# A change to a kernel

A Trainium2 kernel in raw Bass. Each change is traced through the code before it is run; then its result is given, and at the end why.

## The inputs

From the reference program:

~~~python
kernel_name = 'mk_adaln_d4_jaxref_r8_b0dc43'
~~~

The reference program's inputs, by name, type and shape:

~~~text
L0_attn_x: float32 [16, 256, 128]
L0_attn_w_qkv: float32 [128, 384]
L0_attn_w_out: float32 [128, 128]
L0_attn_bandha_gate: float32 [16, 8]
L0_ffn_gate_w: float32 [64, 128]
L0_ffn_gate_bias: float32 [64]
L0_ffn_w_gate: float32 [64, 128, 64]
L0_ffn_w_up: float32 [64, 128, 64]
L0_ffn_w_down: float32 [64, 64, 128]
L0_c: float32 [16, 128]
L0_wmod: float32 [128, 768]
L1_attn_Wq: float32 [128, 256]
L1_attn_Wk: float32 [128, 256]
L1_attn_Wv: float32 [128, 256]
L1_attn_Wo: float32 [256, 128]
L1_attn_lambda_q1: float32 [16, 8]
L1_attn_lambda_k1: float32 [16, 8]
L1_attn_lambda_q2: float32 [16, 8]
L1_attn_lambda_k2: float32 [16, 8]
L1_attn_rms_scale: float32 [16]
L1_ffn_Wfc_s: float32 [128, 512]
L1_ffn_bfc_s: float32 [512]
L1_ffn_Wproj_s: float32 [512, 128]
L1_ffn_bproj_s: float32 [128]
L1_ffn_Wr: float32 [128, 8]
L1_ffn_Wfc: float32 [8, 128, 512]
L1_ffn_bfc: float32 [8, 512]
L1_ffn_Wproj: float32 [8, 512, 128]
L1_ffn_bproj: float32 [8, 128]
L1_c: float32 [16, 128]
L1_wmod: float32 [128, 768]
L2_attn_Wq: float32 [128, 128]
L2_attn_bq: float32 [128]
L2_attn_Wk: float32 [8, 128]
L2_attn_Wv: float32 [8, 128]
L2_attn_bv: float32 [8]
L2_attn_Wo: float32 [128, 128]
L2_attn_bo: float32 [128]
L2_ffn_g1: float32 [128]
L2_ffn_g2: float32 [128]
L2_ffn_wq: float32 [128, 128]
L2_ffn_wk: float32 [128, 32]
L2_ffn_wv: float32 [128, 32]
L2_ffn_wo: float32 [128, 128]
L2_ffn_gate: float32 [128, 4]
L2_ffn_w1: float32 [4, 128, 384]
L2_ffn_w2: float32 [4, 384, 128]
L2_ffn_w3: float32 [4, 128, 384]
L2_c: float32 [16, 128]
L2_wmod: float32 [128, 768]
L3_attn_ln1_w: float32 [128]
L3_attn_ln1_b: float32 [128]
L3_attn_wq: float32 [128, 128]
L3_attn_bq: float32 [128]
L3_attn_wk: float32 [128, 128]
L3_attn_bk: float32 [128]
L3_attn_wv: float32 [128, 128]
L3_attn_bv: float32 [128]
L3_attn_wo: float32 [128, 128]
L3_attn_bo: float32 [128]
L3_attn_ln2_w: float32 [128]
L3_attn_ln2_b: float32 [128]
L3_attn_fc_w: float32 [128, 512]
L3_attn_fc_b: float32 [512]
L3_attn_proj_w: float32 [512, 128]
L3_attn_proj_b: float32 [128]
L3_ffn_w_router: float32 [8, 128]
L3_ffn_w1: float32 [8, 128, 176]
L3_ffn_w2: float32 [8, 176, 128]
L3_ffn_w3: float32 [8, 128, 176]
L3_c: float32 [16, 128]
L3_wmod: float32 [128, 768]
~~~

## The kernel

This version passes the check below. Parts that the changes do not touch are left out, as marked.

~~~python
from contextlib import ExitStack
import numpy as np
import concourse.bass as bass
from concourse import mybir
P = 128
F32 = mybir.dt.float32
BF16 = mybir.dt.bfloat16
ALU = mybir.AluOpType
ACT = mybir.ActivationFunctionType
AX = mybir.AxisListType.X
NB, T, D = 16, 256, 128
NTOK = NB * T
HD = 8
NEG = -1.0e30
# ... lines 15 to 23 stand in the diff
    c = np.zeros((P, C_END), np.float32)
    i = np.arange(P)
    c[:, C_ID:C_ID + P] = np.eye(P)
    c[:, C_MEAN:C_MEAN + P] = 1.0 / D
    c[:, C_TRI:C_TRI + P] = (i[:, None] < i[None, :])
    freq = (1.0 / 10000.0 ** (np.arange(0, HD, 2, dtype=np.float32) / HD)).astype(np.float32)
    ang = (np.arange(T, dtype=np.float32)[None, :] * freq[:, None]).astype(np.float32)
    cos, sin = np.cos(ang), np.sin(ang)
    for r in range(P):
        d = r // 16 % HD
        c[r, C_COS:C_COS + T] = cos[d % 4]
# ... lines 35 to 50 stand in the diff
    u = ((u + 0x7FFF + ((u >> 16) & 1)) >> 16).astype(np.uint16)
    return np.ascontiguousarray(u).view(np.float32)
class Chip:
    def __init__(self, nc, ctx, ins):
        self.nc, self.ctx, self.ins = nc, ctx, ins
        self.sems, self.free = {}, []
        self.XT = self.sb("XT", [P, NTOK])
        self.HT = self.sb("HT", [P, NTOK])
        self.CST = self.sb("CST", [P, C_END])
        self.MOD = self.sb("MOD", [P, 4, 6, NB])
        self.HALF = self.sb("HALF", [P, 64])
        self.ONES = self.sb("ONES", [P, P])
        self.counts = {k: 0 for k in ("in", "act", "step", "run", "pos", "val", "t", "hi", "res", "mid", "lo", "z", "tm")}
        self.bank = [ctx.enter_context(nc.psum_tensor(f"bank{i}", [P, 512], F32)) for i in range(8)]
        self.ID = self.CST[:, C_ID:C_ID + P]
        self.MEAN = self.CST[:, C_MEAN:C_MEAN + P]
    def sb(self, name, shape, dt=F32, ctx=None):
        return (ctx or self.ctx).enter_context(self.nc.sbuf_tensor(name, shape, dt))
    def sem(self, name):
        if name not in self.sems:
            self.sems[name] = self.ctx.enter_context(self.nc.semaphore(name))
        return self.sems[name]
def start_phase(c, x_in):
    nc, b = c.nc, c.bank
    G = 4
    NG = NTOK // (G * P)
    with ExitStack() as ctx:
# ... lines 78 to 80 left out
        SG = c.sb("SGm", [P, 4, 2, NB], ctx=ctx)
# ... lines 82 to 90 left out
        def _(sp):
            sp.dma_start(c.CST[:, :], c.ins["consts"]).then_inc(const_in, 16)
            for g in range(NG):
                sp.dma_start(XS[:, g, :, :], xv[:, g * G:(g + 1) * G, :]).then_inc(x_landed[g], 16)
        @block.scalar
        def _(act):
            for l in range(4):
                act.dma_start(CT[:, l, :], c.ins[f"cT{l}"]).then_inc(mod_in, 16)
                act.dma_start(WM[:, l, :], c.ins[f"wmod{l}"]).then_inc(mod_in, 16)
# ... lines 100 to 141 left out
def end_phase(c, out):
# ... lines 143 to 146 left out
    with ExitStack() as ctx:
# ... lines 148 to 165 left out
        def _(sp):
            for g in range(NG):
                sp.wait_ge(o_copied, g + 1)
                sp.dma_start(ov[:, g * G:(g + 1) * G, :], XS[:, g, :, :]).then_inc(o_out, 16)
            sp.wait_ge(o_out, 16 * NG)
class Signal:
    def __init__(self, sem):
        self.sem, self.base, self.per = sem, 0, 1
    def value(self, b, k=None):
        return b * self.per + (self.base + (self.per if k is None else k))
def after(eng, signal, b, k=None):
    value = signal.value(b, k)
    if not isinstance(value, int) or value > 0:
        eng.wait_ge(signal.sem, value)
def signals(c, **per):
    found = []
    for name, n in per.items():
        s = c.free.pop() if c.free else Signal(c.sem(name))
        s.per = n
        found.append(s)
    return found
def close(c, found, n=NB):
    for s in found:
        s.base += n * s.per
    c.free.extend(reversed(found))
def attention_phase(c, cfg):
    nc, bank = c.nc, c.bank
    NH, HK, HV, VW = cfg["NH"], cfg["HK"], cfg["HV"], cfg["VW"]
    causal, rope, diff = cfg["causal"], cfg.get("rope"), cfg.get("diff")
    centered, eps = cfg["centered"], cfg["eps"]
    R = NH // 16
    KR = HD * min(HK, 16)
    QK = 2 if rope else R
    U = NH // 16
    DF = int(bool(diff))
    PK = 2 if VW == 8 else 1
    NU = NH // 4
    NS = NU // PK
    SV = HV if PK == 1 or HV == 16 else 2 * HV
    KROWS = P if causal else FREE
    R2 = cfg["CW"] // P
    OW = VW + 1
    kof = lambda h: h * HK // NH
    vof = lambda h: h * HV // NH
    vslot = lambda h: vof(h) if PK == 1 else (h ^ 1 if HV == 16 else 2 * vof(h) + 1 - h % 2)
    head = lambda p: p if PK == 1 else p // 8 * 8 + 2 * (p % 4) + p // 4 % 2
    NC = 3 * P if causal else 4 * P
    SCALE = float(HD) ** -0.5
    l = cfg["layer"]
    SRC, DST = cfg["src"], cfg["dst"]
    with ExitStack() as ctx:
        sb = lambda name, shape, dt=F32: c.sb(cfg["name"] + name, shape, dt, ctx)
        QH = sb("QH", [KROWS, 3, NH, T], BF16)
        KH = sb("KH", [KROWS, 3, HK, T], BF16)
        VX = sb("VX", [P, 3, 2 * SV // PK, 2 * PK, 16])
        PR = sb("PR", [P, 8, NC])
        XC, SQ, XN, H = (sb(n, [P, T]) for n in ("XC", "SQ", "XN", "H"))
        VE, RS, DG = sb("VE", [P, 2]), sb("RS", [P, 2]), sb("DG", [P, 2, P])
        QKF = sb("QKF", [P, 2, T])
        RES = sb("RES", [P, 2, T])
        SPL = sb("SPL", [P, R, 3, 2, T], BF16)
        NM3 = sb("NM3", [P, NH, 3])
# ... lines 228 to 233 stand in the diff
        CTT = sb("CTT", [P, R2, T])
        TMP = sb("TMP", [P, T])
        WQ = sb("WQ", [P, (2 if rope else 1) * R * P])
        WK = sb("WK", [P, (2 if rope else 1) * (R * P if HK > 1 else HD)])
        WV = sb("WV", [P, SV * VW])
        WO = sb("WO", [P, R2, D])
        COL = sb("COL", [P, 4])
        if cfg.get("bv"):
            BV = sb("BV", [P, SV * VW])
        if cfg.get("gate"):
            HM, OH, SG, SGM, GATE = sb("HM", [P, P]), sb("OH", [P, T]), sb("SG", [P, 1]), sb("SGM", [P, P]), sb("GATE", [P, T])
        if diff:
            CX2 = sb("CX2", [P, 2, 4, VW])
            LQ = sb("LQ", [P, 4, 16, HD])
            LS, LE, NLAM = sb("LS", [P, 2, 16]), sb("LE", [P, 2, 16]), sb("NLAM", [P, 16])
            CSQ = sb("CSQ", [P, 2, 16, VW])
            CM, CR = sb("CM", [P, 2, 16]), sb("CR", [P, 2, 16])
        w_in, zeroed, vx_ones, sg_ready, sgm_ready, gate_mm, gate_ready, ls_ready, le_ready, lam_ready = (
# ... lines 252 to 258 stand in the diff
                    v_ready=1, v_copied=1, s_ready=NH, s_used=NH, nmq_ready=2 * int(causal), mt_ready=1, mhi_ready=1, mlo_ready=1, m_sent=16 * 2,
                    st_ready=NH, p_ready=NH, pv_done=NU, ct_ready=NS, t_ready=NS, rc_ready=NS, cx_ready=NS,
                    dif_ready=2 * NS * DF, csq_ready=DF, cm_ready=2 * DF, cr_ready=DF, cxn_ready=DF,
                    ctt_ready=1, ctt_copied=1, o_ready=1, tmp_ready=1, x_updated=1)
        (mean_ready, xc_ready, sq_ready, var_ready, ve_ready, rs_ready, dg_ready, bc_ready, xn_ready, h_ready, qk_ready,
         qk_copied, half_ready, rope_ready, hi_ready, res_ready, mid_ready, lo_ready, parts_sent_0, parts_sent_1,
         v_ready, v_copied, s_ready, s_used, nmq_ready, mt_ready, mhi_ready, mlo_ready, m_sent, st_ready, p_ready, pv_done, ct_ready, t_ready, rc_ready,
         cx_ready, dif_ready, csq_ready, cm_ready, cr_ready, cxn_ready, ctt_ready, ctt_copied,
         o_ready, tmp_ready, x_updated) = S
        parts_sent = (parts_sent_0, parts_sent_1)[:R]
        f_ready = rope_ready if rope else qk_copied
        loads = [(WQ[:, :], cfg["wq"]), (WK[:, :], cfg["wk"]), (WV[:, :], cfg["wv"]),
                 (WO[:, :, :].rearrange("p r d -> p (r d)"), cfg["wo"])]
        for n, key in enumerate(("bq", "bo", "cscale", "gain")):
            loads.append((COL[:, n:n + 1], cfg.get(key) or "zero"))
        if cfg.get("bv"):
            loads.append((BV[:, :], cfg["bv"]))
        if cfg.get("gate"):
            loads += [(HM[:, :], "headmask"), (OH[:, :], "phases"), (SG[:, :], cfg["gate"])]
        if diff:
            loads += [(LQ[:, n, :, :].rearrange("p h d -> p (h d)"), f"lam{n}") for n in range(4)]
        NW = 16 * len(loads)
        if PK == 2:
            v_place = lambda j: VX[:, j, :, 1:3, 0:VW]
            v_source = bank[6][:, 0:2 * SV * VW].rearrange("p (m a d) -> p m a d", a=2, d=VW)
        else:
            v_place = lambda j: VX[:, j, :, 0, 0:VW]
            v_source = bank[6][:, 0:2 * SV * VW].rearrange("p (m d) -> p m d", d=VW)
        has = lambda stage, t: not isinstance(t, int) or 0 <= t + stage < NB
        tok = lambda b: slice(b * T, (b + 1) * T) if isinstance(b, int) else bass.ds(b * T, T)
        one = lambda b: slice(b, b + 1) if isinstance(b, int) else bass.ds(b, 1)
        def steps(eng, step):
            for t in range(-2, 2):
                step(t, t % 3)
            with eng.Fori(0, 4) as i:
                for k in range(2, 5):
                    step(i * 3 + k, k % 3)
            for t in range(14, 17):
                step(t, t % 3)
        L_MEAN, L_VAR, L_POW, L_DG, L_BC, L_XN, L_QK, L_V = 0, 2, 2, 3 * U, 4 * U, 5 * U, 6 * U, 10 * U + 2
        L_SPLIT = [10] if rope else [L_QK + 2 + 2 * r * U for r in range(R)]
        L_SCORES = 2
        N_SCORES = cfg["score_slots"]
        heads_at = lambda h: range(*(min(max(k - L_SCORES, 0), N_SCORES) * NH // N_SCORES for k in (h, h + 1)))
        L_NMQ = L_SCORES + N_SCORES
        L_MT = L_NMQ
        L_MSPLIT = L_MT + 1
        burst_at = lambda h: ((h - 5) // 4 % NU, 0 if h >= 5 else -1) if h % 4 == 1 else None
        copy_at = {(4 * PK * (s + 1) + 2) % NH: (s, (4 * PK * (s + 1) + 2) // NH) for s in range(NS)}
        turn_at = {4 * PK * (s + 1) + 4: s for s in range(NS)}
        late = lambda h, at: [(s, p // NH) for p, s in at.items() if p % NH == h]
        L_LAST = 4 * PK * NS + 4 - NH
        L_COMBINE = L_LAST + 2
        L_CTT = L_COMBINE + 4 if diff else L_LAST + 2
        L_OUT, L_TMP = L_CTT + 1, L_CTT + (1 if diff else 2)
        nc.disable_value_cache = True
        block = ctx.enter_context(nc.Block())
        @block.sync
# ... lines 317 to 329 stand in the diff
                    b, j = t + 2, (m + 2) % 3
                    for r in range(R):
                        after(sp, st_ready, b - 3)
                        for a, ready in enumerate((hi_ready, mid_ready, lo_ready)):
                            if has(1, t) and r == R - 1 and a == 2:
                                send_maxima(t, m)
                            after(sp, ready, b, r + 1)
                            for z in range(2 if r == a == 0 else 0):
                                sp.dma_start(QH[MAX0 + z:MAX0 + z + 1, j, :, :], ZR[:, :]).then_inc(parts_sent[0].sem, 16)
                            for n, pair in enumerate(PAIRS):
                                rows = slice(HD * n, HD * n + HD)
                                if pair[0] == a:
                                    sp.dma_start(QH[rows, j, 16 * r:16 * r + 16, :], SPL[:, r, a, 0, :]).then_inc(parts_sent[r].sem, 16)
                                if pair[1] == a:
                                    sp.dma_start(KH[rows, j, 16 * r:16 * r + min(HK, 16), :], SPL[0:KR, r, a, 1, :]).then_inc(parts_sent[r].sem, 16)
            steps(sp, step)
        @block.gpsimd
        def _(pool):
            nc.gpsimd.memset(ZR[:, :], 0.0).then_inc(zeroed, 1)
            nc.gpsimd.memset(QKF[:, :, :], 0.0).then_inc(zeroed, 1)
            nc.gpsimd.memset(VX[:, :, :, :, :], 0.0).then_inc(zeroed, 1)
            pool.wait_ge(zeroed, 3)
            ones = VX[:, :, :, 1:3, VW:OW] if PK == 2 else VX[:, :, :, 1:2, 0:1]
            nc.gpsimd.memset(ones, 1.0).then_inc(vx_ones, 1)
            def step(t, m):
                for h in range(NH):
                    if has(2, t):
                        b = t + 2
                        if h == L_POW:
                            after(pool, ve_ready, b)
                            after(pool, dg_ready, b - 1)
                            nc.gpsimd.tensor_tensor(RS[:, :], VE[:, :], c.HALF[:, 0:2], ALU.pow).then_inc(rs_ready.sem, 1)
                        for n in range(2 if rope else 0):
                            if h == L_QK + 1 + 2 * n:
                                after(pool, qk_copied, b, n + 1)
                                nc.gpsimd.tensor_tensor(QKF[:, n, :], RES[:, 0, :], RES[:, 1, :], ALU.add)\
                                    .then_inc((half_ready, rope_ready)[n].sem, 1)
                        for r in range(R):
                            if h == L_SPLIT[r]:
                                after(pool, hi_ready, b, r + 1)
                                after(pool, lo_ready, b, r)
                                nc.gpsimd.tensor_tensor(RES[:, :, :], QKF[:, :, :], SPL[:, r, 0, :, :], ALU.subtract)\
                                    .then_inc(res_ready.sem, 1)
                                after(pool, mid_ready, b, r + 1)
                                nc.gpsimd.tensor_tensor(SPL[:, r, 2, :, :], RES[:, :, :], SPL[:, r, 1, :, :], ALU.subtract)\
                                    .then_inc(lo_ready.sem, 1)
                    if diff and has(-1, t) and h == L_COMBINE:
                        after(pool, cm_ready, t - 1)
                        nc.gpsimd.tensor_tensor(CR[:, :, :].rearrange("p a h -> p (a h)"), CM[:, :, :].rearrange("p a h -> p (a h)"),
                                                c.HALF[:, 0:32], ALU.pow).then_inc(cr_ready.sem, 1)
# ... lines 380 to 389 stand in the diff
            if diff:
                act.wait_ge(ls_ready, 2)
                nc.scalar.activation(LE[:, :, :], LS[:, :, :], ACT.Exp).then_inc(le_ready, 1)
            def copy_set(b, s):
                after(act, pv_done, b, PK * (s + 1))
                after(act, t_ready, b, s - 1)
                nc.scalar.copy(CTS[:, s % 2, :], bank[4 + s % 2][:, 0:T]).then_inc(ct_ready.sem, 1)
            def step(t, m):
                for h in range(NH):
                    if has(2, t):
                        b = t + 2
                        if h == L_MEAN:
                            if centered:
                                after(act, xc_ready, b)
                            after(act, var_ready, b - 1)
                            nc.scalar.activation(SQ[:, :], XC[:, :] if centered else SRC[:, tok(b)], ACT.Square)\
                                .then_inc(sq_ready.sem, 1)
                        if h == L_XN:
                            after(act, xn_ready, b)
                            after(act, v_ready, b - 1)
                            scale, shift = (c.MOD[:, l, 1, one(b)], c.MOD[:, l, 0, one(b)]) if centered else (COL[:, 3:4], 0.0)
                            nc.scalar.activation(H[:, :], XN[:, :], ACT.Identity, bias=shift, scale=scale).then_inc(h_ready.sem, 1)
                        if h == L_V + 1 and not cfg.get("bv"):
                            after(act, v_ready, b)
                            if isinstance(t, int) and t == -2:
                                act.wait_ge(vx_ones, 1)
                            after(act, pv_done, b - 3)
# ... lines 417 to 425 left out
                    if has(1, t) and h == L_MSPLIT:
# ... lines 427 to 429 left out
                        nc.scalar.copy(M2[:, 0, :], bank[7][0:NH, 0:T]).then_inc(mhi_ready.sem, 1)
                    if has(-1, t):
                        b = t - 1
                        if diff and h == L_COMBINE:
                            after(act, dif_ready, b)
                            nc.scalar.activation(CSQ[:, :, :, :], CX[:, (m - 1) % 3, :, :, :], ACT.Square).then_inc(csq_ready.sem, 1)
                        if h == L_CTT:
                            after(act, ctt_ready, b)
                            after(act, o_ready, b - 1)
                            nc.scalar.activation(CTT[:, :, :].rearrange("p r t -> p (r t)"), bank[7][:, 0:R2 * T], ACT.Identity,
                                                 scale=COL[:, 2:3] if diff else 1.0).then_inc(ctt_copied.sem, 1)
                    if has(0, t):
                        after(act, st_ready, t, h + 1)
                        if h % 4 == 0:
                            after(act, pv_done, t, h // 4 - 1)
                        nc.scalar.activation(PR[:, h % 8, :], bank[2 + h % 2][:, 0:NC], ACT.Exp, scale=SCALE)\
                            .then_inc(p_ready.sem, 1)
                    if h in copy_at and has(-copy_at[h][1], t):
                        copy_set(t - copy_at[h][1], copy_at[h][0])
            steps(act, step)
        @block.tensor
        def _(pe):
            pe.wait_ge(w_in, NW)
            if cfg.get("gate"):
                pe.wait_ge(sgm_ready, 1)
                pe.matmul(bank[6][:, 0:T], SGM[:, :], OH[:, :], start=True, stop=True).then_inc(gate_mm, 1)
                pe.wait_ge(gate_ready, 1)
            def scores(b, j, h):
                after(pe, s_used, b, h - 1)
# ... lines 459 to 465 stand in the diff
                if causal:
                    pe.matmul(o[:, 0:P], q(0), k(0), start=True, stop=True)
                    pe.matmul(o[:, P:2 * P], q(1, FREE), k(0, FREE), start=True, stop=True)
                    mm = pe.matmul(o[:, 2 * P:3 * P], q(1), k(1), start=True, stop=True)
                else:
                    k = KH[0:FREE, j, kof(h), :]
                    pe.matmul(o[:, 0:T], q(0), k, start=True, stop=True)
                    mm = pe.matmul(o[:, T:2 * T], q(1), k, start=True, stop=True)
                mm.then_inc(s_ready.sem, 1)
            def scores_t(b, j, p):
                after(pe, p_ready, b, p - 1)
                if p == 0:
                    after(pe, m_sent, b)
                h = head(p)
                o = bank[2 + p % 2]
                k = lambda n, rows=KROWS: KH[0:rows, j, kof(h), n * P:(n + 1) * P]
                q = lambda n, rows=KROWS: QH[0:rows, j, h, n * P:(n + 1) * P]
                if causal:
                    pe.matmul(o[:, 0:P], k(0), q(0), start=True, stop=True)
                    pe.matmul(o[:, P:2 * P], k(0, FREE), q(1, FREE), start=True, stop=True)
                    mm = pe.matmul(o[:, 2 * P:3 * P], k(1), q(1), start=True, stop=True)
                else:
                    q = QH[0:FREE, j, h, :]
                    pe.matmul(o[:, 0:T], k(0), q, start=True, stop=True)
                    mm = pe.matmul(o[:, T:2 * T], k(1), q, start=True, stop=True)
                mm.then_inc(st_ready.sem, 1)
            def values(b, j, u):
                s, a = u // PK, u % PK
# ... lines 494 to 496 left out
                for n in range(2):
                    for g in range(4):
                        p = 4 * u + g
                        v = vslot(head(p))
                        x = v % PK * 2
                        w = VX[:, j, n * (SV // PK) + v // PK, x:x + 2, :].rearrange("p q x -> p (q x)")
                        o = bank[4 + s % 2][32 * g:32 * g + 32, P if n and causal else 0:T]
                        rhs = PR[:, p % 8, n * T:min(NC, n * T + T)]
                        mm = pe.matmul(o, w, rhs, start=(a == 0 and n == 0), stop=(a == PK - 1 and n == 1), skip_group_check=True)
# ... lines 506 to 511 left out
            def step(t, m):
                for h in range(NH):
                    if has(2, t):
# ... lines 515 to 542 left out
                        if h == L_V:
                            after(pe, qk_copied, b)
                            for n in range(2):
                                mm = pe.matmul(bank[6][:, n * SV * VW:(n + 1) * SV * VW], H[:, n * P:(n + 1) * P], WV[:, :],
# ... lines 547 to 556 left out
                    for s, back in late(h, turn_at):
                        if has(-back, t):
# ... lines 559 to 565 left out
                            if 4 * PK * (s + 1) + 4 - 4 * PK < L_MT < 4 * PK * (s + 1) + 4 and has(1 - back, t):
# ... lines 567 to 569 left out
                    if has(-1, t):
                        b = t - 1
                        if h == L_CTT:
                            if diff:
                                after(pe, cxn_ready, b)
                                if has(0, t):
                                    after(pe, cx_ready, t, 1)
                            else:
                                after(pe, cx_ready, b)
                            for n in range(2):
                                for r in range(R2):
                                    src = CX[:, (m - 1) % 3, n, :, :].rearrange("p h d -> p (h d)")[:, r * P:(r + 1) * P]
                                    mm = pe.transpose(bank[7][:, r * T + n * P:r * T + (n + 1) * P], src, c.ID)
                            mm.then_inc(ctt_ready.sem, 1)
                        if h == L_OUT:
                            after(pe, ctt_copied, b)
                            for r in range(R2):
                                mm = pe.matmul(bank[7][:, 0:T], WO[:, r, :], CTT[:, r, :], start=(r == 0), stop=(r == R2 - 1))
                            mm.then_inc(o_ready.sem, 1)
                    if has(1, t) and h == L_MT:
                        b = t + 1
                        if causal:
                            after(pe, nmq_ready, b)
                        else:
                            after(pe, s_used, b)
                        if diff and has(0, t):
                            after(pe, cx_ready, t, (L_MT - 8) // 4 + 1)
                        if has(-1, t):
                            after(pe, tmp_ready, t - 1)
                        for n in range(2):
                            mm = pe.transpose(bank[7][0:NH, n * P:(n + 1) * P], NMQ[:, n, :], c.ID)
                        mm.then_inc(mt_ready.sem, 1)
# ... lines 602 to 607 stand in the diff
                v.tensor_scalar(SGM[:, :], HM[:, :], SG[:, 0:1], None, ALU.mult).then_inc(sgm_ready, 1)
                v.wait_ge(gate_mm, 1)
                v.tensor_copy(GATE[:, :], bank[6][:, 0:T]).then_inc(gate_ready, 1)
            if diff:
                v.tensor_tensor(LQ[:, 0:4:2, :, :], LQ[:, 0:4:2, :, :], LQ[:, 1:4:2, :, :], ALU.mult).then_inc(ls_ready, 1)
                v.wait_ge(ls_ready, 1)
                v.tensor_reduce(LS[:, :, :], LQ[:, 0:4:2, :, :], AX, ALU.add).then_inc(ls_ready, 1)
                v.wait_ge(le_ready, 1)
                v.scalar_tensor_tensor(NLAM[:, :], LE[:, 1, :], -0.8, LE[:, 0, :], ALU.add, ALU.subtract).then_inc(lam_ready, 1)
                v.tensor_scalar(COL[:, 2:3], COL[:, 2:3], 1.0 - 0.8, None, ALU.mult).then_inc(lam_ready, 1)
                v.wait_ge(lam_ready, 2)
            def turned(b, j, s):
                after(v, t_ready, b, s + 1)
                o = bank[7][:, 0:T].rearrange("p (n g x) -> p n g x", n=2, g=4 * PK)
                after(v, cx_ready, b, s)
                v.reciprocal(RC[:, :, :], o[:, :, :, VW:OW].rearrange("p n g x -> p n (g x)")).then_inc(rc_ready.sem, 1)
                after(v, rc_ready, b, s + 1)
                if s == 0:
                    after(v, ctt_ready, b - 3)
                scale = RC[:, :, :].unsqueeze(3).to_broadcast([P, 2, 4 * PK, VW])
                if not diff:
                    v.tensor_tensor(CX[:, j, :, 8 * s:8 * s + 8, :], o[:, :, :, 0:VW], scale, ALU.mult).then_inc(cx_ready.sem, 1)
                    return
                lam = NLAM[:, 2 * s:2 * s + 2].unsqueeze(1).to_broadcast([P, 2, 2])
                v.tensor_tensor(RC[:, :, 1:4:2], RC[:, :, 1:4:2], lam, ALU.mult).then_inc(dif_ready.sem, 1)
                after(v, dif_ready, b, 2 * s + 1)
                v.tensor_tensor(CX2[:, :, :, :], o[:, :, :, 0:VW], scale, ALU.mult).then_inc(cx_ready.sem, 1)
                after(v, cx_ready, b, s + 1)
                v.tensor_tensor(CX[:, j, :, 2 * s:2 * s + 2, :], CX2[:, :, 0:4:2, :], CX2[:, :, 1:4:2, :], ALU.add).then_inc(dif_ready.sem, 1)
            def maxima(b, h):
# ... lines 638 to 640 left out
                if causal:
# ... lines 642 to 646 left out
            def step(t, m):
                for h in range(NH):
                    if has(2, t):
# ... lines 650 to 668 left out
                        for n in range(QK):
                            if h == L_QK + 2 * n * U + 1:
                                if isinstance(t, int) and t == -2 and n == 0:
                                    v.wait_ge(zeroed, 2)
# ... lines 673 to 690 left out
                        if h == L_V + 1 and cfg.get("bv"):
                            after(v, v_ready, b)
                            if isinstance(t, int) and t == -2:
                                v.wait_ge(vx_ones, 1)
                            after(v, pv_done, b - 3)
                            bv = BV[:, :].rearrange("p (h d) -> p h d", h=SV).unsqueeze(1).to_broadcast([P, 2, SV, VW])
                            v.tensor_tensor(v_place((m + 2) % 3), v_source, bv, ALU.add).then_inc(v_copied.sem, 1)
                    if has(1, t):
# ... lines 699 to 701 left out
                        if h == L_NMQ and causal:
# ... lines 703 to 705 left out
                        if h == L_MSPLIT:
                            after(v, mhi_ready, b)
                            v.tensor_tensor(M2[:, 1, :], bank[7][0:NH, 0:T], M2[:, 0, :], ALU.subtract).then_inc(mlo_ready.sem, 1)
                    if has(-1, t):
                        b = t - 1
                        if diff and h == L_COMBINE:
                            after(v, csq_ready, b)
                            after(v, cr_ready, b - 1)
                            v.tensor_reduce(CM[:, :, :], CSQ[:, :, :, :], AX, ALU.add).then_inc(cm_ready.sem, 1)
                            after(v, cm_ready, b, 1)
                            v.tensor_scalar(CM[:, :, :], CM[:, :, :], 1.0 / VW, 1e-5, ALU.mult, ALU.add).then_inc(cm_ready.sem, 1)
                        if diff and h == L_CTT - 1:
                            after(v, cr_ready, b)
                            cx = CX[:, (m - 1) % 3, :, :, :]
                            v.tensor_tensor(cx, cx, CR[:, :, :].unsqueeze(3).to_broadcast([P, 2, 16, VW]),
                                            ALU.mult).then_inc(cxn_ready.sem, 1)
                        if h == L_TMP:
                            after(v, o_ready, b)
                            after(v, x_updated, b - 1)
                            if cfg.get("plain"):
                                v.tensor_copy(TMP[:, :], bank[7][:, 0:T]).then_inc(tmp_ready.sem, 1)
                            else:
                                v.tensor_scalar(TMP[:, :], bank[7][:, 0:T], COL[:, 1:2], c.MOD[:, l, 2, one(b)],
                                                ALU.add, ALU.mult).then_inc(tmp_ready.sem, 1)
                            after(v, tmp_ready, b)
                            v.tensor_tensor(DST[:, tok(b)], DST[:, tok(b)], TMP[:, :], ALU.add).then_inc(x_updated.sem, 1)
# ... lines 732 to 737 stand in the diff
    return slice(b * n, (b + 1) * n) if isinstance(b, int) else bass.ds(b * n, n)
def one(b):
    return slice(b, b + 1) if isinstance(b, int) else bass.ds(b, 1)
def norm_phase(c, cfg, NT, LG=None, prefetch=()):
    nc, bank, SRC, centered = c.nc, c.bank, cfg["nsrc"], cfg["ncentered"]
    E = cfg.get("E", 0) if LG is not None else 0
    with ExitStack() as ctx:
        sb = lambda name, shape, dt=F32: c.sb(cfg["name"] + "n" + name, shape, dt, ctx)
        XC, SQ, XN = sb("XC", [P, 4, T]), sb("SQ", [P, 2, T]), sb("XN", [P, T])
        H = sb("H", [P, 4, T])
        VE, RS, DG = sb("VE", [P, 2, 2]), sb("RS", [P, 2, 2]), sb("DG", [P, 2, 2, P])
        COL, WR = sb("COL", [P, 2]), sb("WR", [P, max(E, 1)])
        S = signals(c, n_mean=int(centered), n_xc=int(centered), n_sq=1, n_var=1, n_ve=1, n_rs=1, n_dg=1, n_bc=1, n_xn=1,
                    n_h=1, n_copied=1, n_logits=int(E > 0), n_lg=int(E > 0))
        mean, xc, sq, var, ve, rs, dg, bc, xn, hr, copied, logits, lg = S
        w_in = c.sem(cfg["name"] + "n_w_in")
        loads = ([(COL[:, 0:1], cfg["ngain"])] if cfg.get("ngain") else []) \
            + ([(COL[:, 1:2], cfg["nshift"])] if cfg.get("nshift") else []) + ([(WR[:, :], cfg["wr"])] if E else [])
        has = lambda stage, t: not isinstance(t, int) or 0 <= t + stage < NB
        def steps(eng, step):
            for t in range(8):
                step(t, t % 4)
            with eng.Fori(0, 2) as i:
                for k in range(8, 12):
                    step(i * 4 + k, k % 4)
            for t in range(16, NB + 4):
# ... lines 764 to 766 left out
        def _(sp):
            for dst, src in loads:
                sp.dma_start(dst, c.ins[src]).then_inc(w_in, 16)
            for dst, src, sem in prefetch:
                sp.dma_start(dst, c.ins[src]).then_inc(sem, 16)
# ... lines 772 to 824 left out
        def _(v):
            if loads:
                v.wait_ge(w_in, 16 * len(loads))
            def step(t, m):
# ... lines 829 to 861 left out
                if E and has(-4, t):
                    b = t - 4
                    after(v, logits, b)
                    v.tensor_copy(LG[:, bass.ds(b * 2, 2) if not isinstance(b, int) else slice(2 * b, 2 * b + 2), 0:E],
# ... lines 866 to 869 left out
def combine_phase(c, cfg, LG, CB3, CBF):
# ... lines 871 to 873 left out
    with ExitStack() as ctx:
        sb = lambda nm, shape, dt=F32: c.sb(name + "c" + nm, shape, dt, ctx)
# ... lines 876 to 894 left out
        bc3 = lambda a, n: a.unsqueeze(2).to_broadcast([P, N, n])
        loads = [(BIAS[:, :], "rbias")] if E == 64 else []
        @block.sync
        def _(sp):
            for dst, src in loads:
                sp.dma_start(dst, c.ins[src]).then_inc(r_in, 16)
# ... lines 901 to 948 left out
        def _(v):
            count = [b0["step"]]
            def then(ins):
                count[0] += 1
                ins.then_inc(r_step, 1)
                v.wait_ge(r_step, count[0])
            def ranks(key, top, n=GG):
                for a in range(n):
                    if a:
                        v.tensor_tensor(CMP[:, :, a, 0:a], key[:, :, 0:a], key[:, :, a:a + 1].to_broadcast([P, N, a]), ALU.is_ge)
                    last = v.tensor_tensor(CMP[:, :, a, a:n], key[:, :, a:n], key[:, :, a:a + 1].to_broadcast([P, N, n - a]), ALU.is_gt)
# ... lines 960 to 964 left out
            if E == 64:
                v.wait_ge(r_act, b0["act"] + 1)
                g4 = lambda a: a.rearrange("p n (g k) -> p (n g) k", g=8)
                gb = lambda a: a.rearrange("p n g -> p (n g)").unsqueeze(2).to_broadcast([P, N * 8, 8])
                sfc = g4(SFC[:, :, :])
                then(v.tensor_tensor(SFC[:, :, :], PB[:, :, :], BIAS[:, :].unsqueeze(1).to_broadcast([P, N, E]), ALU.add))
# ... lines 971 to 973 left out
                then(v.scalar_tensor_tensor(T1[:, :, :], T1[:, :, :], NEG, SFC[:, :, :], ALU.mult, ALU.add))
# ... lines 975 to 982 left out
                then(v.tensor_scalar(GB[:, :, :], SELG[:, :, :], -NEG, NEG, ALU.mult, ALU.add))
# ... lines 984 to 987 left out
                for n in range(N):
                    last = v.match_replace(SFC[:, n, :], M8[:, n, :], T1[:, n, :], 3.0 * NEG)
# ... lines 990 to 1039 left out
def experts_phase(c, cfg, NT, W1, W3, W2, CB3, CBF, w_in, nw):
# ... lines 1041 to 1053 left out
    with ExitStack() as ctx:
        sb = lambda nm, shape, dt=F32: c.sb(name + "e" + nm, shape, dt, ctx)
# ... lines 1056 to 1064 left out
        S = signals(c, e_g=NCH, e_u=NCH * int(glu), e_act=NCH, e_bc=NBC, e_t1=NCH * int(glu), e_hs=NGT, e_dn=NCH,
                    e_y=int(CBF is not None), e_tmp=2 * int(bool(cfg.get("ybias") or cfg.get("plus"))), e_used=2)
# ... lines 1067 to 1080 left out
        def _(sp):
            for dst, src in small:
                sp.dma_start(dst, c.ins[src]).then_inc(s_in, 16)
        @block.gpsimd
        def _(pool):
            if NBC:
                nc.gpsimd.dma_start(SELB[:, :, :].rearrange("p k x -> p (k x)"), c.ins[cfg["selector"]]).then_inc(sel_in, 16)
        @block.tensor
        def _(pe):
# ... lines 1090 to 1121 left out
            def step(i, j):
                for m in range(NCH):
# ... lines 1124 to 1126 left out
                    elif not isinstance(i, int) or i > 0:
# ... lines 1128 to 1132 left out
        def _(act):
            act.wait_ge(s_in, 16 * len(small))
            def step(i, j):
                for m in range(NCH):
# ... lines 1137 to 1144 left out
                    dst = HS[:, m % 4, :] if not gated[m] else SG[:, q, :]
                    nc.scalar.activation(dst, bank[q][:, :], fn, bias=FB[:, m:m + 1] if cfg.get("hbias") else 0.0)\
# ... lines 1147 to 1149 left out
        def _(v):
# ... lines 1151 to 1166 left out
            def step(i, j):
                for m in range(NCH):
                    q = (j * NCH + m) % 2
                    if m == 2 and (not isinstance(i, int) or i > 0):
# ... lines 1171 to 1187 left out
def linear_attention_phase(c, NT):
    nc, bank = c.nc, c.bank
    N = NT_TILES
    with ExitStack() as ctx:
        sb = lambda nm, shape, dt=F32: c.sb("l" + nm, shape, dt, ctx)
# ... lines 1193 to 1198 left out
        S = signals(c, l_x=1, l_p=1, l_v=1, l_rl=1, l_ex=1, l_f=1, l_m1=1, l_kv=1, l_ks=1, l_m2=1, l_num=1,
                    l_dq=1, l_dn=2, l_rd=1, l_at=1, l_t=1, l_att=1, l_o=1, l_y=1)
        xr, pr, vr, rl, ex, fr, m1, kv, ks, m2, num, dq, dn, rd, at, tr, att, orr, yr = S
        has = lambda stage, t: not isinstance(t, int) or 0 <= t + stage < N
# ... lines 1203 to 1213 left out
        def _(sp):
            for dst, src in loads:
                sp.dma_start(dst, c.ins[src]).then_inc(w_in, 16)
# ... lines 1217 to 1256 left out
        def _(pool):
            def step(t, p):
                if has(1, t):
                    b, j = t + 1, 1 - p
                    fk = FQK[:, j, P:2 * P].rearrange("p (h d) -> p d h", d=8).unsqueeze(2).to_broadcast([P, 8, 8, 16])
                    vv = V[:, j, :].rearrange("p (h e) -> p e h", e=8).unsqueeze(1).to_broadcast([P, 8, 8, 16])
# ... lines 1263 to 1268 left out
        def _(v):
            v.wait_ge(w_in, 16 * len(loads))
            def step(t, p):
# ... lines 1272 to 1283 left out
                if has(0, t):
                    fq = FQK[:, p, 0:P].rearrange("p (h d) -> p h d", d=8).unsqueeze(2).to_broadcast([P, 16, 8, 8])
                    kve = KV[:, :, :].rearrange("p d e -> p e d").unsqueeze(1).to_broadcast([P, 16, 8, 8])
                    after(v, ks, t)
                    v.tensor_tensor(DQ[:, :, :], FQK[:, p, 0:P].rearrange("p (h d) -> p h d", d=8),
                                    KS[:, :].unsqueeze(1).to_broadcast([P, 16, 8]), ALU.mult).then_inc(dq.sem, 1)
# ... lines 1290 to 1305 left out
                if has(0, t):
# ... lines 1307 to 1309 left out
                    v.tensor_tensor(AT[:, p, :].rearrange("p (h e) -> p h e", h=16), NUM[:, :, :],
                                    RD[:, :].unsqueeze(2).to_broadcast([P, 16, 8]), ALU.mult).then_inc(at.sem, 1)
# ... lines 1312 to 1315 left out
        sb = lambda nm, shape, dt=F32: c.sb(cfg["name"] + nm, shape, dt, ctx)
# ... lines 1317 to 1333 left out
def build(nc, ins, out):
    with ExitStack() as ctx:
        c = Chip(nc, ctx, ins)
        nc.disable_value_cache = True
        start_phase(c, ins["x"])
# ... lines 1339 to 1342 left out
        attention_phase(c, dict(ln, name="a0", score_slots=8, layer=0, NH=16, HK=16, HV=16, VW=8, CW=128, causal=True,
                                gate="gate0", wq="wq0", wk="wk0", wv="wv0", wo="wo0", src=c.XT, dst=c.XT))
        ffn(c, dict(xnorm, name="f0", layer=0, nmod=3, gmod=5, wr="wr0", E=64, CAP=128, NCH=32,
                    sel=list(range(32)), glu=True, fn=ACT.Silu, w1="w1_0", w3="w3_0", w2="w2_0", selector="sel0"))
        attention_phase(c, dict(ln, name="a1", score_slots=21, layer=1, NH=32, HK=32, HV=16, VW=16, CW=256, causal=True, diff=True,
                                cscale="cscale", wq="wq1", wk="wk1", wv="wv1", wo="wo1", src=c.XT, dst=c.XT))
# ... lines 1349 to 1351 left out
        attention_phase(c, dict(ln, name="a2", score_slots=8, layer=2, NH=16, HK=1, HV=1, VW=8, CW=128, causal=False,
                                bq="bq2", bv="bv2", bo="bo2", wq="wq2", wk="wk2", wv="wv2", wo="wo2", src=c.XT, dst=c.XT))
        norm_phase(c, dict(xnorm, name="h2", layer=2, nmod=3), c.HT)
        attention_phase(c, dict(name="a4", score_slots=8, layer=2, centered=False, eps=rms["neps"], NH=16, HK=16, HV=4, VW=8, CW=128,
                                causal=True, rope=True, plain=True, gain="g1", wq="wq4", wk="wk4", wv="wv4", wo="wo4",
                                src=c.HT, dst=c.HT))
# ... lines 1358 to 1370 left out
def layout(x):
    f = lambda a: np.ascontiguousarray(np.asarray(a))
    heads = lambda w, n: f(w.reshape(-1, n // 16, 16, HD).transpose(0, 1, 3, 2).reshape(w.shape[0], -1))
    col = lambda a: f(np.asarray(a).reshape(-1, 1))
    i = {"consts": constants(), "x": f(x["L0_attn_x"]), "zero": np.zeros((P, 1), np.float32)}
# ... lines 1376 to 1382 left out
    i["qrows"], i["krows"] = bits16(np.tile(qm, 2)), bits16(np.tile(km, 2))
    i["gate0"] = col(x["L0_attn_bandha_gate"])
    hm, oh = np.zeros((P, P), np.float32), np.zeros((P, T), np.float32)
    for h in range(16):
        cycle = (5, 6, 7, 8)[h % 4]
        for k in range(8):
            hm[h * 8 + k, h::16] = 1.0
            oh[h * 8 + k] = np.arange(T) % cycle == k
# ... lines 1391 to 1393 left out
    for n, key in enumerate(("q1", "k1", "q2", "k2")):
        i[f"lam{n}"] = f(np.broadcast_to(x[f"L1_attn_lambda_{key}"].reshape(1, -1), (P, 128)))
    i["cscale"] = col(np.tile(x["L1_attn_rms_scale"], 8))
    i["wq2"], i["wk2"], i["wv2"], i["wo2"] = heads(x["L2_attn_Wq"].T, 16), f(x["L2_attn_Wk"].T), f(np.tile(x["L2_attn_Wv"].T, 2)), f(x["L2_attn_Wo"].T)
    i["bq2"] = col(x["L2_attn_bq"].reshape(16, 8).T)
    i["bv2"] = f(np.broadcast_to(np.tile(x["L2_attn_bv"], 2), (P, 16)))
    i["bo2"] = col(x["L2_attn_bo"])
    swap = lambda w: w.reshape(D, -1, 2, HD // 2)[:, :, ::-1].reshape(w.shape)
    wq, wk = x["L2_ffn_wq"], np.repeat(x["L2_ffn_wk"].reshape(D, 4, HD), 4, axis=1).reshape(D, -1)
    i["wq4"] = f(np.concatenate([heads(wq, 16), heads(swap(wq), 16)], 1))
    i["wk4"] = f(np.concatenate([heads(wk, 16), heads(swap(wk), 16)], 1))
    i["wv4"], i["wo4"], i["g1"], i["g2"] = f(np.repeat(x["L2_ffn_wv"].reshape(D, 4, 1, HD), 2, axis=2).reshape(D, -1)), f(x["L2_ffn_wo"]), col(x["L2_ffn_g1"]), col(x["L2_ffn_g2"])
    i["wqkv3"] = f(np.concatenate([x[f"L3_attn_w{k}"] for k in "qkv"], 1))
    i["bqkv3"] = f(np.concatenate([x[f"L3_attn_b{k}"] for k in "qkv"]).reshape(1, -1))
# ... lines 1408 to 1414 left out
    i["wr0"], i["rbias"] = f(x["L0_ffn_gate_w"].T), f(np.broadcast_to(x["L0_ffn_gate_bias"], (P, 64)))
    i["w1_1"] = f(np.concatenate([up(x["L1_ffn_Wfc"]), x["L1_ffn_Wfc_s"]], 1))
    i["w2_1"] = f(np.concatenate([down(x["L1_ffn_Wproj"]), down(x["L1_ffn_Wproj_s"])], 1))
    i["hb1"] = f(np.concatenate([chunks(x["L1_ffn_bfc"]), chunks(x["L1_ffn_bfc_s"])], 1))
# ... lines 1419 to 1425 left out
def selector(E, width, n):
    s = np.zeros((P, n, P), np.float32)
# ... lines 1428 to 1431 left out
def kernel(**inputs):
# ... lines 1433 to 1436 left out
    ins = {n: nc.dram_tensor(f"in_{n}", a.shape, mybir.dt.from_np(a.dtype), kind="ExternalInput").ap()
           for n, a in arrays.items()}
    out = nc.dram_tensor("out_0", _OUT, F32, kind="ExternalOutput").ap()
    build(nc, ins, out)
    r = _run(nc, [{f"in_{n}": a for n, a in arrays.items()}], core_ids=[0])
    return r.results[0]["out_0"]
~~~

## The check

Each version is built for the chip and then run in the instruction-level simulator with its race detector on. The run must end, and the outputs must be finite and agree with the reference within bounds. A version can fail by a data race, a semaphore race, a deadlock, NaN or inf, wrong values, a read of memory that it has not written, or a refusal by the build. The simulator fills memory that was never written with NaN and refuses most reads of bytes that still belong to an earlier tile.

## Change 1, to the kernel above

~~~diff
--- before.py
+++ after.py
@@ -15,9 +15,9 @@
 PAIRS = [(0, 0), (0, 1), (1, 0), (0, 2), (2, 0), (1, 1)]
 ROWS = HD * len(PAIRS)
 MAX0 = ROWS
-ZERO0 = MAX0 + 2
 FREE = 65
 MBLK = 4
+ONES2 = float(np.array([0x3F803F80], np.uint32).view(np.float32)[0])
 C_ID, C_MEAN, C_TRI, C_COS, C_SIN = 0, 128, 256, 384, 640
 C_END = C_SIN + T
 def constants():
@@ -35,16 +35,15 @@
         c[r, C_SIN:C_SIN + T] = sin[d % 4] * (-1.0 if d < 4 else 1.0)
     return c
 def mask_rows():
-    q, k = np.zeros((P - MAX0, P), np.float32), np.zeros((P - MAX0, P), np.float32)
+    q, k = np.zeros((64, P), np.float32), np.zeros((64, P), np.float32)
     i = np.arange(P)
     blk, r = i // MBLK, (i % MBLK).astype(np.float32)
-    k[0:2] = 1.0
     for n in range(P // MBLK - 1):
-        q[FREE - MAX0 + n] = blk == n
-        k[FREE - MAX0 + n] = NEG * (blk > n)
+        q[FREE - 64 + n] = blk == n
+        k[FREE - 64 + n] = NEG * (blk > n)
     for n in range(P // MBLK):
-        q[96 - MAX0 + n] = (blk == n) * 2.0 ** (60 - 53 * r)
-        k[96 - MAX0 + n] = (blk == n) * -(2.0 ** (53 * r - 93))
+        q[32 + n] = (blk == n) * 2.0 ** (60 - 53 * r)
+        k[32 + n] = (blk == n) * -(2.0 ** (53 * r - 93))
     return q, k
 def bits16(a):
     u = np.ascontiguousarray(a, np.float32).view(np.uint32)
@@ -228,6 +227,8 @@
         NMQ = sb("NMQ", [P, 2, NH])
         M2 = sb("M2", [NH, 2, T], BF16)
         ZR = sb("ZR", [NH, T], BF16)
+        if causal:
+            QC, KC = sb("QC", [P, T], BF16), sb("KC", [P, T], BF16)
         CTS = sb("CTS", [P, 2, T])
         RC = sb("RC", [P, 2, 4 * PK])
         CX = sb("CX", [P, 3, 2, cfg["CW"] // VW, VW])
@@ -252,7 +253,7 @@
             c.sem(cfg["name"][0:2] + n) if n in ("w_in", "zeroed", "vx_ones") else c.sem(n)
             for n in ("w_in", "zeroed", "vx_ones", "sg_ready", "sgm_ready", "gate_mm", "gate_ready",
                       "ls_ready", "le_ready", "lam_ready"))
-        rows_in = [c.sem(cfg["name"][0:2] + f"rows_in{j}") for j in range(3)]
+        rows_in, rows_ready = c.sem(cfg["name"][0:2] + "rows_in"), c.sem(cfg["name"][0:2] + "rows_ready")
         S = signals(c, mean_ready=int(centered), xc_ready=int(centered), sq_ready=1, var_ready=1, ve_ready=1, rs_ready=1, dg_ready=1, bc_ready=1,
                     xn_ready=1, h_ready=1, qk_ready=QK, qk_copied=QK, half_ready=int(bool(rope)), rope_ready=int(bool(rope)),
                     hi_ready=R, res_ready=R, mid_ready=R, lo_ready=R, parts_sent=16 * 14, parts_sent_1=16 * 12 * (R - 1),
@@ -317,13 +318,17 @@
         def _(sp):
             for dst, src in loads:
                 sp.dma_start(dst, c.ins[src]).then_inc(w_in, 16)
+            if causal:
+                sp.dma_start(QC[64:P, :].bitcast(F32), c.ins["qrows"]).then_inc(rows_in, 16)
+                sp.dma_start(KC[64:P, :].bitcast(F32), c.ins["krows"]).then_inc(rows_in, 16)
             def send_maxima(t, m):
                 after(sp, mlo_ready, t + 1)
                 for a in range(2):
                     sp.dma_start(QH[MAX0 + a:MAX0 + a + 1, (m + 1) % 3, :, :], M2[:, a, :]).then_inc(m_sent.sem, 16)
             def step(t, m):
-                if isinstance(t, int) and t == -2:
+                if isinstance(t, int) and t <= 0:
                     sp.wait_ge(zeroed, 2)
+                    sp.wait_ge(rows_ready, 4 * (t + 2) + 2)
                 if not has(2, t) and has(1, t):
                     send_maxima(t, m)
                 if has(2, t):
@@ -380,10 +385,6 @@
             steps(pool, step)
         @block.scalar
         def _(act):
-            for j in range(3):
-                for dst, src, h, r in ((QH, "qrows", NH, ZERO0), (KH, "krows", HK, MAX0)):
-                    act.dma_start(dst[r:KROWS, j, :, :].bitcast(F32), c.ins[src][r - MAX0:KROWS - MAX0, :].unsqueeze(1).to_broadcast([KROWS - r, h, T // 2]))\
-                        .then_inc(rows_in[j], 16)
             if cfg.get("gate"):
                 act.wait_ge(w_in, NW)
                 nc.scalar.activation(SG[:, :], SG[:, :], ACT.Sigmoid).then_inc(sg_ready, 1)
@@ -459,7 +460,7 @@
                 if h % 16 == 0:
                     after(pe, parts_sent[h // 16], b)
                 if h == 0 and isinstance(b, int) and b < 3:
-                    pe.wait_ge(rows_in[j], 32)
+                    pe.wait_ge(rows_ready, 4 * b + 4)
                 o = bank[h % 2]
                 q = lambda n, rows=KROWS: QH[0:rows, j, h, n * P:(n + 1) * P]
                 k = lambda n, rows=KROWS: KH[0:rows, j, kof(h), n * P:(n + 1) * P]
@@ -602,6 +603,16 @@
             steps(pe, step)
         @block.vector
         def _(v):
+            def fill(j):
+                for dst, value in ((QH, 0.0), (KH, ONES2)):
+                    for rows in (slice(32, 64), slice(64, FREE))[:1 if causal else 2]:
+                        v.memset(dst[rows, j, :, :].rearrange("p h t -> p (h t)").bitcast(F32), value).then_inc(rows_ready, 1)
+                if causal:
+                    if j == 0:
+                        v.wait_ge(rows_in, 32)
+                    for dst, src, n in ((QH, QC, NH), (KH, KC, HK)):
+                        v.tensor_copy(dst[64:P, j, :, :], src[64:P, :].unsqueeze(1).to_broadcast([64, n, T])).then_inc(rows_ready, 1)
+            fill(0)
             v.wait_ge(w_in, NW)
             if cfg.get("gate"):
                 v.wait_ge(sg_ready, 1)
@@ -732,6 +743,8 @@
                     for s, back in late(h - 1, turn_at):
                         if has(-back, t):
                             turned(t - back, (m - back) % 3, s)
+                if isinstance(t, int) and t < 0:
+                    fill(t + 3)
             steps(v, step)
     close(c, S)
 def tok(b, n=T):
~~~

### Trace

1. Hunks in order.
 - Constants: `ZERO0` goes, `ONES2` (bit pattern 0x3F803F80) comes.
 - `mask_rows`: arrays become 64 rows, indexed from partition 64.
 - Buffers: `QC`, `KC` `[P, T]` BF16, causal only.
 - Semaphores: three `rows_in[j]` become one `rows_in` and one `rows_ready` per phase.
 - sync: two loads into `QC`, `KC`; the `zeroed` wait now runs for t <= 0, with a `rows_ready` wait.
 - scalar: the six row DMAs are removed.
 - tensor: `scores` waits `rows_ready` at `4 * b + 4`.
 - vector: `fill(j)` is defined; `fill(0)` runs first, `fill(t + 3)` at the end of steps t = -2 and -1.

2. Row layout. `PAIRS` has 6 entries, so `ROWS = MAX0 = 48`, and data occupies rows 0..47. Rows 48, 49 hold maxima in `QH` and must be 1 in `KH`. Mask rows were 65..95 and 96..127. The new indices `FREE - 64 + n` = 1..31 land on partitions 65..95, and `32 + n` on 96..127, unchanged. `qrows` is `bits16(np.tile(qm, 2))`: 64 x 256 bf16, viewed as 64 x 128 F32. `QC[64:P, :].bitcast(F32)` is 64 x 128. Shapes agree.

3. Do the filled values change the scores? `QH` rows 32..63 become 0.0, `KH` rows 32..63 become bf16 1.0 pairs. Rows 32..47 are later overwritten by the pair DMAs. `QH` rows 48, 49 get `ZR`, then `M2`; `KH` there is 1.0 as before. Rows 50..63 were 0 x 0 and are now 0 x 1. Row 64 is 0 x 0 when causal (index 0 of both mask arrays) and 0 x 1 when not. Each product is 0. A copy of bf16 through fp32 is exact, and the mask powers 2^60 down to 2^-99, and up to 2^66, are normal numbers. The values stay as they were.

4. Are all contracted rows written? Causal uses 128 rows: 0..31 by DMA, 32..63 by memset, 64..127 by copy from `QC[64:P]`, `KC[64:P]`, which the two sync DMAs fill entirely. Non-causal uses 65: rows 0..31, 32..63 and `slice(64, FREE)`. `QC` rows 0..63 are unwritten and unread. No hole remains.

5. Operands. The memsets start at partitions 32 and 64 on SBUF. One slot is contiguous per partition and its offset, `j*NH*T*2` bytes in `QH` and `j*HK*T*2` in `KH`, is a multiple of 4, so the F32 view is aligned. The copy has one SBUF input starting at 64, output at 64, with a broadcast source `[64, n, T]` whose partition dim steps one row. The growth is 2 x 512 = 1024 bytes per partition, small.

6. Counts of `rows_ready`. Causal: one row slice for two tensors gives 2, then 2 copies, so 4. Non-causal: two slices for two tensors, 4. After `fill(j)` the value is 4(j+1): 4, 8, 12. `scores` for b = 0, 1, 2 waits 4, 8, 12, the entire slot j = b. From b = 3 on, slots are already filled and rows 48.. of `KH` are not rewritten. The PE wait holds in both configurations.

7. sync waits. t = -2: m = 1, j = (1+2)%3 = 0, wait 2. t = -1: m = 2, j = 1, wait 6. t = 0: m = 0, j = 2, wait 10. In causal order, the first two increments are the `QH` and `KH` memsets of rows 32..63, so both are done before any DMA to rows 32..49.
 Non-causal order differs: `QH` 32:64, `QH` 64:65, `KH` 32:64, `KH` 64:65. The wait at 2 covers `QH` only. Can `KH[32:40]` (pair (2, 0), sent at a = 0) race with the `KH` memset?

8. That DMA stands behind `after(sp, ready, b, r + 1)` with `hi_ready`. For batch b, hi derives from `H`, and scalar makes `H` after `xn_ready`. The printed scalar steps up to `L_XN` and the whole pool step never write XN, and PE writes only PSUM, so XN is vector's, in its step t = b - 2 (its lines are left out). `fill(0)` precedes all steps; `fill(1)` ends step -2, before XN of b = 1 in step -1; `fill(2)` ends step -1, before XN of b = 2. The Trainium skill states VectorE's queue is strict FIFO and, in its DVE page, that the next op starts only after the pipe empties, unless two instructions are not held; for those it only says they start earlier. Does XN's signal then cover the memset? XN also waits on a long round trip: `ve_ready`, pool's `rs_ready`, the dg and bc stages through PE. The code elsewhere signals only the last of several vector writes (`last = v.match_replace(...)` in a loop), so a later vector increment is taken to carry the earlier writes. The `+ 2` wait is short for a2, but the data chain orders the DMA behind the memset.

9. Other races. `fill(1)`'s copies to rows 64..127 and sync's DMAs to rows 0..49 of the same slot touch disjoint partitions. PE reads slot 0 meanwhile: other bytes. `send_maxima` in step -1 writes slot (2+1)%3 = 0 rows 48, 49, filled long before. `v.wait_ge(rows_in, 32)` needs both DMAs in full, 16 + 16, and no other increments exist on that semaphore; a partial mix cannot meet it. `rows_ready` is incremented by vector alone.

10. Deadlock? `fill(0)` waits only for sync's loads, which sync issues before any wait. sync's step -1 waits 6, reached at the end of vector's step -2. That step handles only b = 0 preparation ahead of `fill(1)`, and needs nothing sync sends in step -1. sync's step 0 waits 10, reached at the end of vector's step -1: b = 1 preparation plus maxima of b = 0, which need scores of b = 0, hence parts sent in sync's step -2 and `rows_ready` 4. `mlo_ready` for b = 0 comes from that same vector step, and sync's `send_maxima` for b = 0 is issued in step -1, before the wait for 10. PE's wait of 12 comes at t = 1, after `fill(2)`. No cycle.

11. Removed scalar block: its six DMAs had no waits with them, and its only consumer, `rows_in[j]` at 32, is the replaced PE wait. Repeating `zeroed` at 2 for t = -1, 0 is met at once. Names use `cfg["name"][0:2]`: a0, a1, a2, a4, distinct, so counts start at zero in each phase.

12. Weighing. The riskiest access is sync's DMA into `KH` rows 32..47 in the non-causal phase, which the `rows_ready` wait does not itself cover; `after(sp, ready, b, r + 1)` on `hi_ready`, reached through vector's XN behind `fill`, closes it. Values, counts and waits trace out. The forecast is a pass, with that link through partly unprinted vector lines as the remaining doubt.

Verdict before the run: it passes the check (chance of passing: 83 in 100).

### Result

The version passed the check.

## Why change 1 passed

A near version failed with a data race:

~~~text
RaceCondition: Serialization hazard (Pool instruction with Q7 core 2 writing SBUF partitions 32-47 then Pool instruction with Q7 core 0 writing SBUF partitions 32-47): the earlier instruction is Pool instruction #9 and engine Pool is only synchronized with Pool instructions through #6 when the current instruction issues; two Q7 cores both reading, or both writing, the same 16 SBUF partitions at the same time can corrupt data and hang the Pool engine (seen on trn2 hardware). Make the Pool engine wait for the earlier instruction's completion before it issues the current one.
Earlier instruction:
[cut]
~~~

From that version to this one (the hunks that bear on the fault; 2 others are left out):

~~~diff
--- before.py
+++ after.py
@@ -329,5 +328,6 @@
             def step(t, m):
                 if isinstance(t, int) and t <= 0:
-                    sp.wait_ge(zeroed, 3 + NFILL * (t + 3))
+                    sp.wait_ge(zeroed, 2)
+                    sp.wait_ge(rows_ready, 4 * (t + 2) + 2)
                 if not has(2, t) and has(1, t):
                     send_maxima(t, m)
@@ -354,14 +354,7 @@
             nc.gpsimd.memset(QKF[:, :, :], 0.0).then_inc(zeroed, 1)
             nc.gpsimd.memset(VX[:, :, :, :, :], 0.0).then_inc(zeroed, 1)
-            for j in range(3):
-                for row in range(32, FREE, 32):
-                    some = slice(row, min(row + 32, FREE))
-                    if row == 32 or not causal:
-                        nc.gpsimd.memset(QH[some, j, :, :].rearrange("p h t -> p (h t)").bitcast(F32), 0.0).then_inc(zeroed, 1)
-                        nc.gpsimd.memset(KH[some, j, :, :].rearrange("p h t -> p (h t)").bitcast(F32), ONES2).then_inc(zeroed, 1)
-                if j == 0:
-                    pool.wait_ge(zeroed, 3)
-                    ones = VX[:, :, :, 1:3, VW:OW] if PK == 2 else VX[:, :, :, 1:2, 0:1]
-                    nc.gpsimd.memset(ones, 1.0).then_inc(vx_ones, 1)
+            pool.wait_ge(zeroed, 3)
+            ones = VX[:, :, :, 1:3, VW:OW] if PK == 2 else VX[:, :, :, 1:2, 0:1]
+            nc.gpsimd.memset(ones, 1.0).then_inc(vx_ones, 1)
             def step(t, m):
                 for h in range(NH):
@@ -467,6 +460,6 @@
                 if h % 16 == 0:
                     after(pe, parts_sent[h // 16], b)
-                if h == 0 and causal and isinstance(b, int) and b < 3:
-                    pe.wait_ge(rows_ready, 2 * b + 2)
+                if h == 0 and isinstance(b, int) and b < 3:
+                    pe.wait_ge(rows_ready, 4 * b + 4)
                 o = bank[h % 2]
                 q = lambda n, rows=KROWS: QH[0:rows, j, h, n * P:(n + 1) * P]
@@ -612,9 +605,13 @@
         def _(v):
             def fill(j):
-                for dst, src, n in ((QH, QC, NH), (KH, KC, HK)):
-                    v.tensor_copy(dst[64:P, j, :, :], src[64:P, :].unsqueeze(1).to_broadcast([64, n, T])).then_inc(rows_ready, 1)
-            if causal:
-                v.wait_ge(rows_in, 32)
-                fill(0)
+                for dst, value in ((QH, 0.0), (KH, ONES2)):
+                    for rows in (slice(32, 64), slice(64, FREE))[:1 if causal else 2]:
+                        v.memset(dst[rows, j, :, :].rearrange("p h t -> p (h t)").bitcast(F32), value).then_inc(rows_ready, 1)
+                if causal:
+                    if j == 0:
+                        v.wait_ge(rows_in, 32)
+                    for dst, src, n in ((QH, QC, NH), (KH, KC, HK)):
+                        v.tensor_copy(dst[64:P, j, :, :], src[64:P, :].unsqueeze(1).to_broadcast([64, n, T])).then_inc(rows_ready, 1)
+            fill(0)
             v.wait_ge(w_in, NW)
             if cfg.get("gate"):
~~~

The rows from partition 32 up could most easily break through the engine that fills them. Here `fill` does it with `v.memset(dst[rows, j, :, :]...)` on the Vector engine, so no Pool write starts at partition 32. Every printed Pool operand starts at partition 0, so each Q7 core keeps the same 16 partitions.

The near version issued `nc.gpsimd.memset(QH[some, j, :, :]...)` with `some` starting at 32, right after the memsets of `QKF` and `VX` and, for j = 0, ahead of `pool.wait_ge(zeroed, 3)`. Q7 cores count from the operand's start partition. Partitions 32-47 belong to core 2 in a memset from 0, and to core 0 in one from 32. The message reports exactly that: core 2 then core 0, with #9 not yet awaited and Pool synchronized only through #6. The pair is likely the `VX` memset and the first `QH` memset.

The rule comes from the message. The Trainium skill adds that consecutive Pool instructions are no barrier between the cores.

With the fill on Vector, `rows_ready` orders it: `pe.wait_ge(rows_ready, 4 * b + 4)` covers all four increments per slot. In the non-causal phase sync's `4 * (t + 2) + 2` covers only `QH`. The `KH` memset is then likely covered by the `hi_ready` chain, partly left out.

The trace in hindsight. The forecast was right. Steps 6 to 8 decided it: four increments per fill, waits of 2, 6 and 10 on sync and 4, 8 and 12 on PE, all of which recount correctly. 

Step 8 rested on left-out vector lines for XN and on an inference that a later vector increment carries earlier memsets; step 10 rested on left-out lines for when `scores` runs. The simulator result settles the non-causal `KH` doubt and the deadlock doubt for the simulator only; on a chip, not run.

The trace did not compare the start partitions of the Pool instructions, the hazard that the near run exposes. Step 8 uses the fact that the fill is on Vector only for its queue order.

To carry over. When a fill of rows that start above partition 0 is placed on an engine, check on Pool whether a neighbouring instruction with another start partition gives the same 16 partitions to a different Q7 core with no completion wait between them.
